# A change to a kernel

A Trainium2 kernel in raw Bass. Each change is traced through the code before it is run; then its result is given, and at the end why.

## The inputs

From the reference program:

~~~python
kernel_name = 'mk_gnn_preln_d4_gnn_r32_31e075'
~~~

The reference program's inputs, by name, type and shape:

~~~text
x: float32 [3125, 128]
src: int32 [50000]
dst: int32 [50000]
L0_gnn_W_lin: float32 [128, 128]
L0_gnn_W_agg: float32 [128, 128]
L1_gnn_W_l1: float32 [256, 128]
L1_gnn_b_l1: float32 [256]
L1_gnn_W_r1: float32 [256, 128]
L1_gnn_W_l2: float32 [256, 256]
L1_gnn_b_l2: float32 [256]
L1_gnn_W_r2: float32 [256, 256]
L1_gnn_res1_W: float32 [256, 128]
L1_gnn_res1_b: float32 [256]
L1_gnn_res2_W: float32 [256, 128]
L1_gnn_res2_b: float32 [256]
L1_gnn_fc1_W: float32 [256, 256]
L1_gnn_fc1_b: float32 [256]
L1_gnn_fc2_W: float32 [256, 256]
L1_gnn_fc2_b: float32 [256]
L1_gnn_fc3_W: float32 [128, 256]
L1_gnn_fc3_b: float32 [128]
L2_gnn_W_self: float32 [128, 128]
L2_gnn_b_self: float32 [128]
L2_gnn_W_nei: float32 [128, 128]
L2_gnn_b_nei: float32 [128]
L3_gnn_W: float32 [128, 128]
L3_gnn_W_self: float32 [128, 128]
L3_gnn_a_in: float32 [4, 64]
L3_gnn_a_out: float32 [4, 64]
L3_gnn_bias: float32 [128]
L3_gnn_ln_gamma: float32 [128]
L3_gnn_ln_beta: float32 [128]
~~~

## The kernel

This version passes the check below. Parts that the changes do not touch are left out, as marked.

~~~python
from contextlib import ExitStack
import numpy as np
import concourse.bass as bass
from concourse import mybir
F32 = mybir.dt.float32
F16 = mybir.dt.float16
BF16 = mybir.dt.bfloat16
I32 = mybir.dt.int32
ALU = mybir.AluOpType
ACT = mybir.ActivationFunctionType
AX_X = mybir.AxisListType.X
P = 128
N_NODES, N_EDGES, D = 3125, 50000, 128
TILES = -(-N_NODES // P)
NP_ = TILES * P
TAIL = N_NODES - (TILES - 1) * P
EP = 125
EC = N_EDGES // EP
GROUP = 8
CHUNKS = -(-(N_EDGES // P + TILES) // (2 * GROUP)) * 2 * GROUP
STEPS = CHUNKS // (2 * GROUP)
SLOTS = 2 * GROUP
QUAD = 4
GROUPS = 2 * STEPS
LAP = 4
LAPS = GROUPS // LAP
AHEAD_OH, AHEAD_T = 3, 2
BLK = 400
NBLK = NP_ // BLK
# ... lines 30 to 32 left out
SPLIT = 3
ROW_ATT = D + SPLIT * HEADS
RING1 = 3
NEG_BIG = -float(2.0 ** 100)
BANK = 512
DEG_COL = NP_
C_ID, C_TRI, C_TRII, C_IOTA, C_ONE, C_MASK = 0, 128, 256, 384, 384 + CHUNKS, 384 + CHUNKS + 128
C_PICK = C_MASK + 1
C_ALL = C_PICK + HEADS * P
_W = [("L0_lin", D), ("L0_agg", D), ("l1", H1), ("r1", H1), ("l2", 2 * H1), ("r2", 2 * H1), ("res1", H1),
      ("res2", H1), ("fc1", 2 * H1), ("fc2", 2 * H1), ("fc3", 2 * D), ("L2_self", D), ("L2_nei", D),
      ("L3_W", D), ("L3_self", D), ("L3_WT", D)]
W_AT = {}
# ... lines 46 to 54 left out
def linker(eng, sem):
    count = [0]
    def link(ins):
        count[0] += 1
        ins.then_inc(sem, 1)
        eng.wait_ge(sem, count[0])
    return link
def gnn_kernel(nc, edges, x_in, consts, weights, bias_cols, bias_rows, attn, out, dbg=None):
    with ExitStack() as ctx:
        def sb(name, shape, dt=F32):
            return ctx.enter_context(nc.sbuf_tensor(name, shape, dt))
        def sem(name):
            return ctx.enter_context(nc.semaphore(name))
        def dram(name, shape):
            return nc.dram_tensor(name, shape, F32, kind="Internal").ap()
        PS = ctx.enter_context(nc.psum_tensor("PS", [P, 8 * BANK], F32))
        cst = sb("cst", [P, C_ALL])
        ident, tri, tri_incl = cst[:, C_ID:C_ID + P], cst[:, C_TRI:C_TRI + P], cst[:, C_TRII:C_TRII + P]
        iota = cst[:, C_IOTA:C_IOTA + CHUNKS]
# ... lines 74 to 77 left out
        brow = sb("brow", [P, ROWS, D])
        x = sb("x", [P, TILES, D])
        h = sb("h", [P, TILES, D])
        hT = sb("hT", [P, NP_])
        big = sb("big", [P, 16000])
        rdeg = sb("rdeg", [P, NP_])
        idx = sb("idx", [P, 2, CHUNKS], I32)
        key = sb("key", [P, 2, CHUNKS])
        tile_off = sb("tile_off", [1, 2, CHUNKS], I32)
        tile_sel = sb("tile_sel", [TILES, 2, CHUNKS])
        G = sb("G", [P, SLOTS, D + SPLIT * HEADS])
        OH = sb("OH", [P, SLOTS, P])
        G_flat = G[:, :, :].rearrange("p s f -> p (s f)")
        narrow = [G[:, s, 0:D] for s in range(SLOTS)]
# ... lines 92 to 97 left out
        chunk_tile = sb("chunk_tile", [P, 2, CHUNKS])
# ... lines 99 to 107 left out
        comb = rdeg[:, :].rearrange("p (t f) -> p t f", t=TILES)
# ... lines 109 to 112 left out
        ring2 = big[:, 0:RING2 * GROUP * D].rearrange("p (b j f) -> p b j f", b=RING2, j=GROUP)
# ... lines 114 to 118 left out
        ex_rest = big[:, 6656:6656 + HEADS * CHUNKS].rearrange("p (h k) -> p h k", h=HEADS)
        sender = hT[:, 0:1664].rearrange("p (h k) -> p h k", h=HEADS)
        reset = hT[:, 1664:1664 + 2 * CHUNKS].rearrange("p (a k) -> p a k", a=2)
        eq = OH[:, :, :].rearrange("p s e -> p (s e)").bitcast(BF16).rearrange("p (g j e) -> p g j e", g=LAP, j=GROUP)
        OHb = OH[:, :, :].bitcast(BF16)[:, :, 0:P]
        idxbuf = sb("idxbuf", [P, 2, GROUP], I32)
        score_buf = sb("score_buf", [P, 2, GROUP, SPLIT * HEADS], BF16)
        exs = sb("exs", [P, 2, GROUP, SPLIT * HEADS], BF16)
        idxbuf1 = sb("idxbuf1", [P, RING1, GROUP], I32)
        zeros = sb("zeros", [P, BANK], BF16)
        st = sb("st", [P, 8, TILES])
        eps = sb("eps", [P, 2])
        masks = big[0:EP, 0:TILES * EC // 2].bitcast(BF16)
        scan = big[0:EP, TILES * EC // 2:TILES * EC // 2 * 3]
# ... lines 133 to 141 stand in the diff
        cnt_i = sb("cnt_i", [P, 2, TILES], I32)
        col = sb("col", [TILES, 4])
# ... lines 144 to 157 stand in the diff
        T_att = [dram(f"T_att{d}", [NP_, D + SPLIT * HEADS]) for d in range(2)]
        spill = [dram(f"spill{d}", [P, CHUNKS * D]) for d in range(2)]
        loaded_edges = sem("loaded_edges")
        loaded_consts = sem("loaded_consts")
        loaded_x = sem("loaded_x")
        loaded_w = sem("loaded_w")
# ... lines 164 to 169 stand in the diff
        counts_summed = sem("counts_summed")
        chunks_ready = sem("chunks_ready")
        chunks_summed = sem("chunks_summed")
        bounds_ready = sem("bounds_ready")
        tiles_summed = sem("tiles_summed")
        where_ready = sem("where_ready")
        perm_used = sem("perm_used")
        perm_done = sem("perm_done")
        sorted_ready = sem("sorted_ready")
# ... lines 179 to 186 left out
        var_ready = sem("var_ready")
        std_ready = sem("std_ready")
        h_ready = sem("h_ready")
        hT_summed = sem("hT_summed")
        hT_ready = sem("hT_ready")
# ... lines 192 to 195 left out
        wx_ready = sem("wx_ready")
# ... lines 197 to 227 left out
        er_ready = sem("er_ready")
        arg_ready = sem("arg_ready")
        ex_ready = sem("ex_ready")
        scaled_ready = sem("scaled_ready")
        den_ready = sem("den_ready")
# ... lines 233 to 238 stand in the diff
        PASS_GROUPS = EC // U
        def place_dve(v, d, pause):
            k_i, o_i = e_i[:, 1 - d, :], e_i[:, d, :]
            a, b, lo, hi = (sort_v[:, i, :] for i in range(4))
            dve_link(v.tensor_scalar(ev_i[:, 0, :], k_i, 7, None, ALU.arith_shift_right))
            dve_link(v.tensor_copy(tl, ev_i[:, 0, :]))
            m3 = masks.rearrange("p (t j) -> p t j", t=TILES)
            s3 = scan.rearrange("p (t j) -> p t j", t=TILES)
            dve_link(v.tensor_tensor(m3, iota[0:EP, 0:TILES].unsqueeze(2).to_broadcast([EP, TILES, EC]),
                                     tl.unsqueeze(1).to_broadcast([EP, TILES, EC]), ALU.is_equal))
# ... lines 249 to 251 left out
            end, n, before, first = (cnt[0:EP, i, :] for i in range(4))
            dve_link(v.tensor_copy(end, s3[:, :, EC - 1]))
            v.tensor_copy(before[:, 1:TILES], end[:, 0:TILES - 1])
            dve_link(v.memset(before[:, 0:1], 0.0))
            v.tensor_tensor(n, end, before, ALU.subtract).then_inc(counts_ready, 1)
# ... lines 257 to 261 left out
            dve_link(v.tensor_tensor(before, PS[0:EP, EARLIER:EARLIER + TILES], before, ALU.subtract))
# ... lines 263 to 267 left out
            dve_link(v.tensor_tensor(col[:, 2:3], col[:, 1:2], col[:, 0:1], ALU.subtract))
# ... lines 269 to 272 left out
            dve_link(v.scalar_tensor_tensor(tile_sel[:, d, :], past, neg_mask[0:TILES, :], since, ALU.mult, ALU.add))
            v.wait_ge(tiles_summed, d + 1)
            v.tensor_copy(chunk_tile[:, d, :], PS[:, TILE_AT:TILE_AT + CHUNKS])
            dve_link(v.tensor_copy(tile_off[0:1, d, :], PS[0:1, TILE_AT:TILE_AT + CHUNKS]))
            dve_link(v.tensor_tensor_scan(cnt[:, 4, :], totb, totb, 0.0, ALU.add, ALU.max))
            dve_link(v.tensor_tensor(cnt[:, 3, :], cnt[:, 4, :], totb, ALU.subtract))
            dve_link(v.tensor_scalar(first, first, float(P), -1.0, ALU.mult, ALU.add))
            dve_link(v.tensor_tensor(first, first, before, ALU.add))
            dve_link(v.tensor_tensor(s3, s3, first.unsqueeze(2).to_broadcast([EP, TILES, EC]), ALU.add))
            pause(3)
            dve_link(v.tensor_tensor(s3, s3, m3, ALU.mult))
            pause(4)
            dve_link(v.tensor_reduce(tl, scan.rearrange("p (t j) -> p j t", t=TILES), AX_X, ALU.add))
            pause(5)
            dve_link(v.tensor_copy(ev_i[:, 0, :], tl))
            dve_link(v.tensor_scalar(ev_i[:, 1, :], ev_i[:, 0, :], 7, None, ALU.arith_shift_right))
            dve_link(v.tensor_scalar(ev_i[:, 2, :], ev_i[:, 0, :], P - 1, None, ALU.bitwise_and))
            dve_link(v.tensor_copy(a, ev_i[:, 1, :]))
            dve_link(v.tensor_copy(b, ev_i[:, 2, :]))
            dve_link(v.tensor_scalar(ev_i[:, 1, :], k_i, P - 1, None, ALU.bitwise_and))
            dve_link(v.tensor_scalar(ev_i[:, 2, :], o_i, 256.0, 1.0, ALU.mult, ALU.add))
            dve_link(v.tensor_tensor(ev_i[:, 0, :], ev_i[:, 1, :], ev_i[:, 2, :], ALU.add))
            dve_link(v.tensor_scalar(ev_i[:, 1, :], ev_i[:, 0, :], 1023, None, ALU.bitwise_and))
# ... lines 296 to 318 stand in the diff
                     skip_group_check=True)
        def decode_dve(v, d, lo, hi):
            dve_link(v.scalar_tensor_tensor(cmp_i[:, 0, :], hi, 1024.0, lo, ALU.mult, ALU.add))
# ... lines 322 to 342 stand in the diff
            t.matmul(PS[:, COUNT:COUNT + TILES], ones[0:EP, :], n, start=True, stop=True)
            t.matmul(PS[0:EP, EARLIER:EARLIER + TILES], tri[0:EP, 0:EP], n, start=True, stop=True)
            t.matmul(PS[0:TILES, TOTAL:TOTAL + 1], n, ones[0:EP, 0:1], start=True, stop=True).then_inc(counts_summed, 1)
            t.wait_ge(chunks_ready, d + 1)
            t.matmul(PS[0:TILES, UPTO:UPTO + 1], tri_incl[0:TILES, 0:TILES], col[:, 0:1],
                     start=True, stop=True).then_inc(chunks_summed, 1)
            t.wait_ge(bounds_ready, d + 1)
            t.matmul(PS[:, TILE_AT:TILE_AT + CHUNKS], ones[0:TILES - 1, :], scan_cmp[0:TILES - 1, 0, :],
                     start=True, stop=True).then_inc(tiles_summed, 1)
        STEP_GROUPS = 4
        BEHIND = (STEPS - PASS_GROUPS // STEP_GROUPS, 1)
        def base(r):
            return r * STEPS
        def round_act(a, r, d):
            def step(i, half, first):
                if r or not first:
                    a.wait_ge(used[half], base(r) + i)
                c = bass.ds(i * SLOTS + half * GROUP, GROUP)
                a.copy(idxbuf[:, half, :], idx[:, d, c]).then_inc(idx_ready, 1)
            for half in range(2):
                step(0, half, True)
            with a.Fori(1, STEPS) as i:
                for half in range(2):
                    step(i, half, False)
        def round_pool(p, r, table, slots):
            def step(i):
                for half in range(2):
                    p.wait_ge(idx_ready, 2 * (base(r) + i) + half + 1)
                    p.sem_inc(gathers_begun)
                    for j in range(GROUP):
                        s = half * GROUP + j
                        p.indirect_dma_start(out=slots[s], out_offset=None, in_=table[:, :],
                                             in_offset=bass.IndirectOffsetOnAxis(ap=idxbuf[:, half, j:j + 1], axis=0)) \
                            .then_inc(landed[s], 16)
            with p.Fori(0, STEPS) as i:
                step(i)
        def one_hots(v, r, d, i, half, first=False):
            if r or not first:
                v.wait_ge(used[half], base(r) + i)
            c = bass.ds(i * SLOTS + half * GROUP, GROUP)
            v.tensor_tensor(OH[:, half * GROUP:(half + 1) * GROUP, :],
                            iota[:, 0:P].unsqueeze(1).to_broadcast([P, GROUP, P]),
                            key[:, d, c].unsqueeze(2).to_broadcast([P, GROUP, P]), ALU.is_equal).then_inc(oh_ready, 1)
        def round_dve(v, r, d, begin=1):
# ... lines 387 to 389 left out
            last = STEPS
            if r < 2:
                last = BEHIND[r] + PASS_GROUPS // STEP_GROUPS
                with v.Fori(BEHIND[r], last) as i:
                    for half in range(2):
# ... lines 395 to 408 stand in the diff
                else:
                    decode_dve(v, 1, lo_keep, payload)
        def load_tiles(t, d, c):
            regs = [t.alloc_register(f"off{j}_{nc.next_id()}") for j in range(GROUP)]
            t.load(regs, tile_off[0:1, d, c])
            return [t.snap(g, min_val=0, max_val=TILES - 1) for g in regs]
        def clear_psum(t):
            for k in range(7):
                t.matmul(PS[:, k * BANK:(k + 1) * BANK], zeros[:, 0:P], zeros[:, 0:BANK], start=True, stop=False,
                         skip_group_check=True)
        def add_to(t, where, lhsT, rhs):
            return t.matmul(where, lhsT, rhs, start=False, stop=True, skip_group_check=True)
        def round_pe(t, r, d, degrees):
            clear_psum(t)
            def step(i, behind):
                for half in range(2):
                    tiles = load_tiles(t, d, bass.ds(i * SLOTS + half * GROUP, GROUP))
                    t.wait_ge(oh_ready, 2 * (base(r) + i) + half + 1)
                    for j in range(GROUP):
                        s = half * GROUP + j
                        t.wait_ge(landed[s], 16 * (base(r) + i + 1))
                        last = add_to(t, PS[:, bass.ds(tiles[j] * P, P)], G[:, s, 0:D], OH[:, s, :])
                        if degrees:
                            last = add_to(t, PS[:, bass.ds(tiles[j] + DEG_COL, 1)], OH[:, s, :], ones[:, 0:1])
                    last.then_inc(used[half], 1)
# ... lines 434 to 440 stand in the diff
                    step(i, False)
                place_pe(t, 1)
                begin = 2
# ... lines 444 to 450 stand in the diff
                    step(i, True)
            if begin < STEPS:
                with t.Fori(begin, STEPS) as i:
                    step(i, False)
            for half in range(2):
                t.wait_ge(used[half], base(r + 1))
            t.drain().then_inc(round_done, 1)
        def wide_pe(t, r, d):
            clear_psum(t)
            with t.Fori(0, STEPS) as i:
                for half in range(2):
                    tiles = load_tiles(t, d, bass.ds(i * SLOTS + half * GROUP, GROUP))
                    t.wait_ge(oh_ready, 2 * (base(r) + i) + half + 1)
                    for q in range(2):
                        t.wait_ge(added, i * SLOTS + half * GROUP + q * QUAD + 1)
                        for j in range(q * QUAD, (q + 1) * QUAD):
                            s = half * GROUP + j
                            t.wait_ge(landed[s], 16 * (base(r) + i + 1))
                            at = 7 * BANK + (j % QUAD) * P
                            last = t.matmul(PS[:, at:at + P], wide[s][:, D:], OH[:, s, :], start=True, stop=True)
                        last.then_inc(chunks_here, 1)
                        for j in range(q * QUAD, (q + 1) * QUAD):
                            s = half * GROUP + j
                            last = add_to(t, PS[:, bass.ds(tiles[j] * P, P)], wide[s][:, 0:D], OH[:, s, :])
# ... lines 475 to 478 left out
        def wide_dve(v, r, d):
            acc = agg2T[:, 1, :]
            v.memset(acc, 0.0).then_inc(added, 1)
            def add(i, half):
                tiles = load_tiles(v, d, bass.ds(i * SLOTS + half * GROUP, GROUP))
                for q in range(2):
                    v.wait_ge(chunks_here, 4 * i + 2 * half + q + 1)
                    for j in range(q * QUAD, (q + 1) * QUAD):
                        v.wait_ge(added, i * SLOTS + half * GROUP + j + 1)
                        where = acc[:, bass.ds(tiles[j] * P, P)]
                        at = 7 * BANK + (j % QUAD) * P
                        v.tensor_tensor(where, where, PS[:, at:at + P], ALU.add).then_inc(added, 1)
            for half in range(2):
                one_hots(v, r, d, 0, half)
            with v.Fori(0, STEPS - 1) as i:
# ... lines 494 to 498 left out
            v.wait_ge(added, CHUNKS + 1)
            dve_link(v.tensor_tensor(acc, acc, rdeg[:, :], ALU.mult))
        def bc(a, n):
            return a.unsqueeze(2).to_broadcast([P, a.shape[1], n])
        def norm_dve(v, n, relu):
            src = x if relu else h
            dve_link(v.tensor_reduce(st[:, 0, :], src[:, :, :], AX_X, ALU.add))
            dve_link(v.tensor_scalar(st[:, 0, :], st[:, 0, :], 1.0 / D, None, ALU.mult))
            dve_link(v.tensor_tensor(h[:, :, :], src[:, :, :], bc(st[:, 0, :], D), ALU.subtract))
            dve_link(v.tensor_tensor(scr, h[:, :, :], h[:, :, :], ALU.mult))
            v.tensor_reduce(st[:, 1, :], scr, AX_X, ALU.add).then_inc(var_ready, 1)
            v.wait_ge(std_ready, n + 1)
            dve_link(v.reciprocal(st[:, 3, :], st[:, 2, :]))
            if relu:
                v.scalar_tensor_tensor(h[:, :, :], h[:, :, :], 0.0, bc(st[:, 3, :], D), ALU.max, ALU.mult) \
# ... lines 514 to 519 stand in the diff
        def transposes_pe(t, src_of, sem_):
            for k in range(TILES):
                last = t.transpose(PS[:, k * P:(k + 1) * P], src_of(k), ident)
            last.then_inc(sem_, 1)
        def node_major(t, pairs, sem_):
            for k in range(TILES):
# ... lines 526 to 529 left out
        def wt(name, c=0, width=P):
            at = W_AT[name] + c
            return W[:, at:at + width]
        def agg_dve(v, r, dst, degrees, exact_one):
            v.wait_ge(round_done, r + 1)
            if degrees:
                n = degrees - 1
                deg = PS[:, DEG_COL:DEG_COL + TILES]
                if exact_one:
                    dve_link(v.tensor_scalar(st[:, 4, :], deg, 1.0, None, ALU.max))
                else:
                    dve_link(v.tensor_scalar(st[:, 4, :], deg, 1e-12, None, ALU.add))
                dve_link(v.reciprocal(st[:, 5, :], st[:, 4, :]))
                dve_link(v.tensor_copy(dst, PS[:, 0:NP_]))
                v.tensor_tensor(h[:, :, :], ident.unsqueeze(1).to_broadcast([P, TILES, P]), bc(st[:, 5, :], P),
                                ALU.mult).then_inc(diag_ready, 1)
                v.wait_ge(rdeg_summed, n + 1)
                dve_link(v.tensor_copy(rdeg[:, :], PS[:, 0:NP_]))
                v.tensor_tensor(dst, dst, rdeg[:, :], ALU.mult).then_inc(agg_ready, 1)
            else:
                v.tensor_tensor(dst, PS[:, 0:NP_], rdeg[:, :], ALU.mult).then_inc(agg_ready, 1)
        def rdeg_pe(t, n):
            t.wait_ge(diag_ready, n)
            hf = h[:, :, :].rearrange("p t f -> p (t f)")
            for a0 in range(0, NP_, BANK):
                a1 = min(a0 + BANK, NP_)
                last = t.matmul(PS[:, a0:a1], ones, hf[:, a0:a1], start=True, stop=True)
            last.then_inc(rdeg_summed, 1)
        def ps2(bank):
            return PS[:, bank * BANK:(bank + 2) * BANK].rearrange("p (c n) -> p c n", c=2)[:, :, 0:BLK]
        def lin_pe(t, bank, terms, sem_=None):
            for ob in range(2):
                o = PS[:, (bank + ob) * BANK:(bank + ob) * BANK + BLK]
                for n, (name, c, rhs) in enumerate(terms):
                    last = t.matmul(o, wt(name, c * H1 + ob * P), rhs, start=(n == 0), stop=(n == len(terms) - 1))
            if sem_ is not None:
                last.then_inc(sem_, 1)
        def elu_act(a, n, X, bname):
            a.wait_ge(lin_ready, n)
            for ob in range(2):
                last = a.activation(blk[:, X, 0, ob, :], PS[:, (2 * X + ob) * BANK:(2 * X + ob) * BANK + BLK], ACT.Exp,
                                    bias=bcol[:, BCOL[bname] + ob:BCOL[bname] + ob + 1])
            last.then_inc(exp_ready, 1)
        def elu_dve(v, n, X, bname, dest, res=None):
            v.wait_ge(exp_ready, n)
            e, o = blk[:, X, 0, :, :], blk[:, X, 1, :, :]
            for ob in range(2):
                last = v.tensor_scalar(o[:, ob, :], PS[:, (2 * X + ob) * BANK:(2 * X + ob) * BANK + BLK],
# ... lines 578 to 580 left out
            if res is None:
# ... lines 582 to 585 left out
            for ob in range(2):
                at = (4 + 2 * X + ob) * BANK
                c = BCOL[res[0]] + ob
                last = v.scalar_tensor_tensor(dest[:, ob, :], PS[:, at:at + BLK], bcol[:, c:c + 1], e[:, ob, :],
# ... lines 590 to 592 left out
        def cols(i, X):
            return bass.ds(i * (2 * BLK) + X * BLK, BLK)
        def sage1_pe(t):
            with t.Fori(0, PAIRS) as i:
# ... lines 597 to 599 left out
        def chain_pe(t):
            with t.Fori(0, PAIRS) as i:
# ... lines 602 to 614 left out
        def sage1_act(a):
            with a.Fori(0, PAIRS) as i:
                for X in range(2):
                    elu_act(a, 2 * i + 1 + X, X, "b_l1")
        def chain_act(a):
            with a.Fori(0, PAIRS) as i:
# ... lines 621 to 623 left out
        def sage1_dve(v):
            with v.Fori(0, PAIRS) as i:
                for X in range(2):
                    elu_dve(v, 2 * i + 1 + X, X, "b_l1", h1T[:, :, cols(i, X)])
        def chain_dve(v):
            with v.Fori(0, PAIRS) as i:
# ... lines 630 to 635 left out
        def top_act(a, r, d):
            def indices(i, half, spills=None):
                c = bass.ds(i * SLOTS + half * GROUP, GROUP)
# ... lines 639 to 642 left out
            def step(i, more):
                for half in range(2):
# ... lines 645 to 647 left out
                    at = (4 + 2 * half) * BANK
# ... lines 649 to 658 left out
        def late_top_act(a, r, d):
# ... lines 660 to 665 left out
            def take(i, half):
                a.wait_ge(sT_summed, 2 * (STEPS * d + i) + half + 1)
                bank = PS[0:SPLIT * HEADS, (4 + 2 * half) * BANK:(5 + 2 * half) * BANK].bitcast(BF16)
                a.copy(sT[0:SPLIT * HEADS, half * GROUP:(half + 1) * GROUP, :],
                       bank.rearrange("p (j e) -> p j e", j=GROUP)).then_inc(sT_ready, 1)
# ... lines 671 to 679 left out
        def top_pe(t, r, d):
            with t.Fori(0, STEPS) as i:
                for half in range(2):
                    n = 2 * (STEPS * d + i) + half
                    at = (4 + 2 * half) * BANK
                    if d == 1:
                        t.wait_ge(scores_brought, 2 * i + half + 1)
                        bank = PS[0:SPLIT * HEADS, at:at + BANK].bitcast(BF16)
# ... lines 688 to 697 left out
                    for j in range(GROUP):
                        s = half * GROUP + j
                        bank = (j % 4) * BANK
                        t.wait_ge(reduced, n * GROUP + j + 1)
                        t.matmul(PS[:, bank:bank + BANK], OHb[:, s, :],
                                 big_id[:, :].unsqueeze(1).to_broadcast([P, HEADS, P]), start=True, stop=False,
                                 skip_group_check=True)
# ... lines 705 to 708 left out
                    t.nop().then_inc(used[half], 1)
# ... lines 710 to 712 left out
        def top_dve(v, r, d):
            with v.Fori(0, STEPS) as i:
                for half in range(2):
# ... lines 716 to 722 left out
                    for j in range(GROUP):
                        v.wait_ge(masked_ready, n * GROUP + j + 1)
                        bank = (j % 4) * BANK
# ... lines 726 to 730 left out
        def guard_dve(v, d):
# ... lines 732 to 757 left out
            v.nop().then_inc(mrb_ready, 1)
# ... lines 759 to 766 left out
            def take(i, b):
# ... lines 768 to 770 left out
                at = (4 + b % 2) * BANK
# ... lines 772 to 789 left out
        def guard_pe(t, d):
            t.wait_ge(reduced, 4 + CHUNKS * (d + 1))
# ... lines 792 to 797 left out
            def turn(i, b):
# ... lines 799 to 801 left out
                bank = PS[:, (b % LAP) * BANK:(b % LAP + 1) * BANK].bitcast(BF16)
# ... lines 803 to 805 left out
            def take(i, b):
# ... lines 807 to 809 left out
                for j in range(GROUP):
                    at = (4 + b % 2) * BANK + 24 * j
# ... lines 812 to 825 left out
        def guard_act(a, d):
            for half in range(2):
                a.wait_ge(spilled[half], 16 * STEPS)
            with a.Fori(0, LAPS) as i:
                for b in range(LAP):
# ... lines 831 to 833 left out
                    bank = PS[:, b * BANK:(b + 1) * BANK].bitcast(BF16)
                    a.copy(ohT[:, b, :, :], bank.rearrange("p (j e) -> p j e", j=GROUP)).then_inc(ohT_ready, 1)
            a.wait_ge(arg_ready, d + 1)
            a.activation(ex, ex, ACT.Exp).then_inc(ex_ready, 1)
        def spill_sp(sp, r, d):
            with sp.Fori(0, STEPS) as i:
                for half in range(2):
# ... lines 841 to 843 left out
                    sp.dma_start(spill[d][:, c].rearrange("p (j f) -> p j f", j=GROUP),
                                 G[:, half * GROUP:(half + 1) * GROUP, 0:D]).then_inc(spilled[half], 16)
            for half in range(2):
                sp.wait_ge(spilled[half], 16 * STEPS)
        def ahead_pool(p, r, d):
            p.wait_ge(self_summed, 1)
            def gather(i, b, first=False):
# ... lines 851 to 854 left out
                p.wait_ge(idx_copied, i * RING1 + b + 1)
                p.sem_inc(gathers_begun)
# ... lines 857 to 860 left out
            def send(i, b):
                p.wait_ge(landed1[b], 16 * GROUP * (i + 1))
                g = i * RING1 + b
                p.tensor_copy(sE[d][:, bass.ds(g * GROUP, GROUP), :], ring1[:, b, :, D:]).then_inc(scores_here, 1)
                p.wait_ge(scores_here, g + 1)
                p.sem_inc(spills_begun)
                p.dma_start(spill[d][:, bass.ds(g * (GROUP * D), GROUP * D)].rearrange("p (j f) -> p j f", j=GROUP),
                            ring1[:, b, :, 0:D]).then_inc(spilled1[b], 16)
# ... lines 869 to 883 left out
        def back_sp(sp, d):
            if d == 1:
                for b in range(RING1):
                    sp.wait_ge(spilled1[b], 16 * (GROUPS // RING1 + (b < GROUPS % RING1)))
# ... lines 888 to 894 left out
        def weighted_dve(v, d):
# ... lines 896 to 902 left out
            v.nop().then_inc(exb_ready, 1)
            with v.Fori(0, LAPS) as i:
                for b in range(RING2):
# ... lines 906 to 908 left out
                    c = bass.ds((i * RING2 + b) * GROUP, GROUP)
                    v.tensor_tensor(OH[:, half * GROUP:(half + 1) * GROUP, :],
                                    iota[:, 0:P].unsqueeze(1).to_broadcast([P, GROUP, P]),
                                    key[:, d, c].unsqueeze(2).to_broadcast([P, GROUP, P]), ALU.is_equal) \
# ... lines 913 to 915 left out
                    v.tensor_tensor(g, g, ex[:, :, c].rearrange("p h k -> p k h").unsqueeze(3)
                                    .to_broadcast([P, GROUP, HEADS, HD]), ALU.mult).then_inc(scaled_ready, 1)
        def weighted_act(a, d):
            with a.Fori(0, LAPS) as i:
                for b in range(RING2):
                    a.wait_ge(oh_third, GROUPS * d + RING2 * i + b + 1)
                    half = b % 2
                    c = bass.ds((i * RING2 + b) * GROUP, GROUP)
                    a.copy(exs[:, half, :, :].rearrange("p j (s h) -> p s h j", s=SPLIT), exb[:, :, :, c])
                    a.copy(OHw[:, half, :, :], OH[:, half * GROUP:(half + 1) * GROUP, :]).then_inc(oh_cast, 1)
        def weighted_pe(t, d):
            clear_psum(t)
            with t.Fori(0, LAPS) as i:
                for b in range(RING2):
                    c = bass.ds((i * RING2 + b) * GROUP, GROUP)
# ... lines 931 to 933 left out
                    for j in range(GROUP):
                        s = (b % 2) * GROUP + j
                        add_to(t, PS[:, bass.ds(tiles[j] * P, P)], OH[:, s, :], ring2[:, b, j, :])
                    t.wait_ge(oh_cast, n + 1)
                    for j in range(GROUP):
                        at = bass.ds(tiles[j] * (SPLIT * HEADS) + DEG_COL, SPLIT * HEADS)
                        last = add_to(t, PS[:, at], OHw[:, b % 2, j, :], exs[:, b % 2, j, :])
# ... lines 941 to 943 left out
        def weighted_out_dve(v, d):
# ... lines 945 to 950 left out
            dve_link(v.reciprocal(rden[:, 1, :], den))
            hv = h[:, :, :].rearrange("p t (h f) -> p (t h) f", h=HEADS)
            dve_link(v.tensor_tensor(hv, PS[:, 0:NP_].rearrange("p (n f) -> p n f", f=HD),
                                     rden[:, 1, :].unsqueeze(2).to_broadcast([P, n, HD]), ALU.mult))
            dve_link(v.tensor_tensor(comb, comb, h[:, :, :], ALU.add))
            v.nop().then_inc(den_ready, 1)
# ... lines 957 to 962 left out
        landed1 = [sem(f"landed1_{b}") for b in range(RING1)]
        spilled1 = [sem(f"spilled1_{b}") for b in range(RING1)]
# ... lines 965 to 972 left out
        table = {n: sem(f"table_{n}") for n in ("h0", "h1", "g", "h2", "att")}
# ... lines 974 to 977 left out
        rowsum = sb("rowsum", [P, D])
# ... lines 979 to 981 left out
        def _(sp):
            sp.dma_start(e_i[:, :, :], edges.rearrange("k (p j) -> p k j", p=EP)).then_inc(loaded_edges, 16)
            sp.dma_start(cst[:, :], consts).then_inc(loaded_consts, 16)
            sp.wait_ge(x_cleared, 1)
            with sp.Fori(0, TILES - 1) as i:
                sp.dma_start(x[:, bass.ds(i, 1), :].rearrange("p t f -> p (t f)"), x_in[bass.ds(i * P, P), :]) \
                    .then_inc(loaded_x, 16)
            sp.dma_start(x[0:TAIL, TILES - 1, :], x_in[(TILES - 1) * P:N_NODES, :]).then_inc(loaded_x, 16)
            sp.dma_start(W[:, :], weights).then_inc(loaded_w, 16)
            sp.dma_start(bcol[:, :], bias_cols).then_inc(loaded_b, 16)
            sp.dma_start(brow[:, :, :], bias_rows.unsqueeze(0).to_broadcast([P, ROWS, D])).then_inc(loaded_b, 16)
            sp.dma_start(attn_sb[:, :], attn).then_inc(loaded_b, 16)
            sp.wait_ge(h_ready, 1)
            sp.dma_start(table_rows("h0"), h[:, :, :]).then_inc(table["h0"], 16)
            sp.wait_ge(h_ready, 2)
            sp.dma_start(table_rows("h1"), h[:, :, :]).then_inc(table["h1"], 16)
            sp.wait_ge(h1_ready, 1)
            sp.dma_start(table_rows("g")[:, :, 0:D], h[:, :, :]).then_inc(table["g"], 16)
            sp.wait_ge(h1_ready, 2)
            sp.dma_start(table_rows("g")[:, :, D:], h1N).then_inc(table["g"], 16)
            sp.wait_ge(h_ready, 3)
            sp.dma_start(table_rows("h2"), h[:, :, :]).then_inc(table["h2"], 16)
            sp.wait_ge(proj_ready, 1)
            sp.wait_ge(parts_ready, 1)
            for d in range(2):
                rows = T_att[d].rearrange("(t p) f -> p t f", p=P)
                sp.dma_start(rows[:, :, 0:D], h[:, :, :]).then_inc(table["att"], 16)
                sp.dma_start(rows[:, :, D:], parts[:, d, :, :]).then_inc(table["att"], 16)
# ... lines 1010 to 1015 left out
            sp.dma_start(out[(TILES - 1) * P:N_NODES, :], x[0:TAIL, TILES - 1, :]).then_inc(stored, 16)
            sp.wait_ge(stored, 32)
        @block.gpsimd
        def _(p):
            p.memset(x[:, TILES - 1, :], 0.0).then_inc(x_cleared, 1)
# ... lines 1021 to 1026 stand in the diff
            p.wait_ge(table["att"], 64)
            round_pool(p, 4, T_att[0], [G[:, s, :] for s in range(SLOTS)])
# ... lines 1029 to 1046 stand in the diff
            dve_link(v.tensor_scalar(bcol_m1[:, :], bcol[:, :], -1.0, None, ALU.add))
            dve_link(v.tensor_tensor(rowsum[:, :], brow[:, ROW["L2_self"], :], brow[:, ROW["L2_nei"], :], ALU.add))
            def row(a):
                return a.unsqueeze(1).to_broadcast([P, TILES, D])
            ps3 = PS[:, 0:NP_].rearrange("p (t f) -> p t f", t=TILES)
            for half in range(2):
# ... lines 1053 to 1056 left out
            place_dve(v, 1, between)
# ... lines 1058 to 1060 left out
            dve_link(v.tensor_reduce(st[:, 6, :], h[:, :, :], AX_X, ALU.add))
            v.nop().then_inc(sumsq_ready, 1)
            v.wait_ge(len_ready, 1)
            dve_link(v.tensor_scalar(st[:, 7, :], st[:, 7, :], 1e-12, None, ALU.max))
            dve_link(v.reciprocal(st[:, 6, :], st[:, 7, :]))
            dve_link(v.tensor_tensor(h[:, :, :], ps3, bc(st[:, 6, :], D), ALU.mult))
            dve_link(v.tensor_tensor(x[:, :, :], x[:, :, :], h[:, :, :], ALU.add))
            norm_dve(v, 1, True)
            v.wait_ge(hT_ready, 2)
            round_dve(v, 1, 0)
            agg_dve(v, 1, aggT, 0, True)
            v.sem_inc(act_done, 2)
# ... lines 1073 to 1082 left out
            norm_dve(v, 2, True)
            v.wait_ge(hT_ready, 3)
# ... lines 1085 to 1089 left out
            norm_dve(v, 3, True)
            v.wait_ge(hT_ready, 4)
            v.wait_ge(score_summed, 1)
            dve_link(v.tensor_copy(score[:, :, :], PS[:, 7 * BANK:7 * BANK + TILES * SC]
                                   .rearrange("p (t c) -> p t c", t=TILES)))
            for d in range(2):
# ... lines 1096 to 1098 left out
                for k in range(SPLIT):
# ... lines 1100 to 1102 left out
                    if k < SPLIT - 1:
                        dve_link(v.tensor_tensor(left, rest, part, ALU.subtract))
                        rest = left
            v.nop().then_inc(parts_ready, 1)
# ... lines 1107 to 1110 left out
            v.nop().then_inc(self_ready, 1)
# ... lines 1112 to 1114 left out
            v.sem_inc(reduced, 4)
            v.sem_inc(er_ready, 2)
# ... lines 1117 to 1123 left out
            norm_dve(v, 4, False)
            dve_link(v.tensor_tensor(h[:, :, :], h[:, :, :], row(brow[:, ROW["gamma"], :]), ALU.mult))
# ... lines 1126 to 1128 left out
        def _(t):
            t.wait_ge(loaded_consts, 16)
            t.wait_ge(zeros_ready, 1)
            t.wait_ge(loaded_w, 16)
            t.wait_ge(loaded_b, 48)
            t.matmul(PS[:, 7 * BANK:7 * BANK + SC], wt("L3_WT"), attn_sb[:, :], start=True, stop=True) \
                .then_inc(wx_summed, 1)
            def h_tile(k):
                return h[:, k, :]
            t.wait_ge(h_ready, 1)
            transposes_pe(t, h_tile, hT_summed)
            t.wait_ge(hT_ready, 1)
# ... lines 1141 to 1146 stand in the diff
            t.wait_ge(agg_ready, 1)
            node_major(t, [(hT, wt("L0_lin")), (aggT, wt("L0_agg"))], out0_summed)
            t.wait_ge(h_ready, 2)
            transposes_pe(t, h_tile, hT_summed)
            t.wait_ge(hT_ready, 2)
            round_pe(t, 1, 0, False)
# ... lines 1153 to 1164 left out
            node_major(t, [(agg2T[:, 0, :], wt("fc3", 0)), (agg2T[:, 1, :], wt("fc3", D))], fc3_summed)
            t.wait_ge(h_ready, 3)
            transposes_pe(t, h_tile, hT_summed)
            t.wait_ge(hT_ready, 3)
            t.wait_ge(sorted_ready, 2)
# ... lines 1170 to 1173 left out
            t.wait_ge(h_ready, 4)
            transposes_pe(t, h_tile, hT_summed)
            t.wait_ge(hT_ready, 4)
            t.wait_ge(wx_ready, 1)
            for k in range(TILES):
                last = t.matmul(PS[:, 7 * BANK + k * SC:7 * BANK + (k + 1) * SC], hT[:, k * P:(k + 1) * P], Wx[:, :],
# ... lines 1180 to 1185 left out
            for d in range(2):
                for hd in range(HEADS):
                    at = (d * HEADS + hd) * P
                    last = t.transpose(PS[0:TILES, at:at + P], score[:, :, 8 * d + HEADS + hd], ident)
            last.then_inc(rT_summed, 1)
            t.wait_ge(rT_ready, 1)
            t.sem_inc(turned, LAP)
            t.sem_inc(er_summed, LAP)
            t.sem_inc(weighed, RING2)
# ... lines 1195 to 1200 left out
        @block.scalar
        def _(a):
            def copy_hT(n):
                a.wait_ge(hT_summed, n)
                a.copy(hT[:, :], PS[:, 0:NP_]).then_inc(hT_ready, 1)
            a.wait_ge(wx_summed, 1)
# ... lines 1207 to 1212 stand in the diff
            a.activation(h[:, :, :], PS[:, 0:NP_].rearrange("p (t f) -> p t f", t=TILES), ACT.Square) \
                .then_inc(square_ready, 1)
            a.wait_ge(sumsq_ready, 1)
            a.activation(st[:, 7, :], st[:, 6, :], ACT.Sqrt).then_inc(len_ready, 1)
            norm_act(a, 1)
            copy_hT(2)
            round_act(a, 1, 0)
# ... lines 1220 to 1224 left out
            round_act(a, 2, 0)
# ... lines 1226 to 1228 left out
            act_link(a.activation(scr, scr, ACT.Exp, scale=-1.0))
            a.activation(scr, scr, ACT.Ln, bias=1.0).then_inc(log_ready, 1)
            norm_act(a, 2)
            copy_hT(3)
            a.wait_ge(sorted_ready, 2)
            round_act(a, 3, 1)
            norm_act(a, 3)
            copy_hT(4)
            a.wait_ge(rT_ready, 1)
            a.sem_inc(ohT_ready, LAP)
# ... lines 1239 to 1243 left out
def pack_consts():
# ... lines 1245 to 1248 left out
    c[:, C_IOTA:C_IOTA + CHUNKS] = np.arange(CHUNKS)
# ... lines 1250 to 1266 left out
def pack_bias_cols(g):
    names = {"b_l1": "b_l1", "b_l2": "b_l2", "res1": "res1_b", "res2": "res2_b", "fc1": "fc1_b", "fc2": "fc2_b"}
    c = np.zeros((P, B_ALL), np.float32)
    for n, at in BCOL.items():
        c[:, at:at + 2] = g("L1_gnn_" + names[n]).reshape(2, P).T
# ... lines 1272 to 1279 left out
def kernel(**inp):
# ... lines 1281 to 1286 left out
    arrays = {"edges": np.stack([g("src"), g("dst")]), "x_in": g("x"), "consts": pack_consts(),
# ... lines 1288 to 1291 left out
    out = nc.dram_tensor("out", [N_NODES, D], F32, kind="ExternalOutput").ap()
# ... lines 1293 to 1295 left out
~~~

## The check

Each version is built for the chip and then run in the instruction-level simulator with its race detector on. The run must end, and the outputs must be finite and agree with the reference within bounds. A version can fail by a data race, a semaphore race, a deadlock, NaN or inf, wrong values, a read of memory that it has not written, or a refusal by the build. The simulator fills memory that was never written with NaN and refuses most reads of bytes that still belong to an earlier tile.

## Change 1, to the kernel above

~~~diff
--- before.py
+++ after.py
@@ -133,9 +133,6 @@
         scan_cmp = big[0:TILES, 15000:15000 + 2 * CHUNKS].rearrange("p (a b) -> p a b", a=2)
         cmp_i = big[:, 2048:2048 + 2 * CHUNKS].bitcast(I32).rearrange("p (a b) -> p a b", a=2)
         e_i = sb("e_i", [EP, 2, EC], I32)
-        h_cols = h[0:EP, :, :].rearrange("p t f -> p (t f)")
-        ev_i = h_cols[:, 0:3 * EC].bitcast(I32).rearrange("p (a b) -> p a b", a=3)
-        tl = h_cols[:, 3 * EC:4 * EC]
         sort_v = big[0:EP, 0:4 * EC].rearrange("p (a b) -> p a b", a=4)
         lo_keep = big[:, 4 * EC:4 * EC + CHUNKS]
         cnt = sb("cnt", [P, 6, TILES])
@@ -144,14 +141,22 @@
         col_i = sb("col_i", [TILES, 2], I32)
         iota_h = sb("iota_h", [P, CHUNKS], F16)
         U = 5
-        work = sb("work", [P, max(U * (CHUNKS + 2 * P), 8 * BLK)])
+        U0 = 4
+        ACT_COLS = 3
+        work = sb("work", [P, max(U * (CHUNKS + P), RING1 * GROUP * ROW_ATT)])
+        ev_i = work[0:EP, 0:3 * EC].bitcast(I32).rearrange("p (a b) -> p a b", a=3)
+        tl = work[0:EP, 3 * EC:4 * EC]
+        A0 = [m[0:EP, g * U0 * CHUNKS // 2:(g + 1) * U0 * CHUNKS // 2].bitcast(F16).rearrange("p (j c) -> p j c", j=U0)
+              for m in (G_flat, OH[:, :, :].rearrange("p s e -> p (s e)")) for g in range(2)]
+        B0 = work[0:EP, 0:4 * U0 * P].bitcast(F16).rearrange("p (g j k c) -> p g j k c", g=4, j=U0, k=2)
+        eq0 = work[0:EP, 4 * U0 * P:6 * U0 * P].bitcast(F16).rearrange("p (g j c) -> p g j c", g=4, j=U0)
         W_flat = W[:, 0:CHUNKS * SPLIT * HEADS // 2]
         sE = [a.bitcast(BF16).rearrange("p (k c) -> p k c", c=SPLIT * HEADS)
               for a in (h[:, :, :].rearrange("p t f -> p (t f)")[:, 0:CHUNKS * SPLIT * HEADS // 2], W_flat)]
         ring1 = work[:, 0:RING1 * GROUP * ROW_ATT].rearrange("p (b j f) -> p b j f", b=RING1, j=GROUP)
         OHw = G_flat[:, 0:GROUP * P].bitcast(BF16).rearrange("p (g j e) -> p g j e", g=2, j=GROUP)
         A = work[0:EP, 0:U * CHUNKS].bitcast(F16).rearrange("p (g j c) -> p g j c", g=2, j=U)
-        B = work[0:EP, U * CHUNKS:U * (CHUNKS + 2 * P)].bitcast(F16).rearrange("p (g j k c) -> p g j k c", g=2, j=U, k=2)
+        B = work[0:EP, U * CHUNKS:U * (CHUNKS + P)].bitcast(F16).rearrange("p (g j c) -> p g j c", g=2, j=U)
         wide = [(G_flat if s < GROUP else work)[:, s % GROUP * H1:(s % GROUP + 1) * H1] for s in range(SLOTS)]
         blk = work[:, 0:8 * BLK].rearrange("p (x o c n) -> p x o c n", x=2, o=2, c=2)
         T = {n: dram(f"T_{n}", [NP_, w]) for n, w in (("h0", D), ("h1", D), ("g", H1), ("h2", D))}
@@ -164,6 +169,12 @@
         loaded_b = sem("loaded_b")
         dve_step = sem("dve_step")
         act_step = sem("act_step")
+        pool_step = sem("pool_step")
+        eq_ready = sem("eq_ready")
+        payload_ready = sem("payload_ready")
+        perm0_used = sem("perm0_used")
+        placed = sem("placed")
+        rstd_ready = sem("rstd_ready")
         zeros_ready = sem("zeros_ready")
         x_cleared = sem("x_cleared")
         counts_ready = sem("counts_ready")
@@ -233,6 +244,7 @@
         x_final = sem("x_final")
         stored = sem("stored")
         dve_link = linker(nc.vector, dve_step)
+        pool_link = linker(nc.gpsimd, pool_step)
         act_link = linker(nc.scalar, act_step)
         block = ctx.enter_context(nc.Block())
         COUNT, EARLIER, TOTAL, UPTO, TILE_AT = 7 * BANK, 7 * BANK + TILES, 7 * BANK + 50, 7 * BANK + 51, 7 * BANK + 96
@@ -296,23 +308,18 @@
             dve_link(v.tensor_scalar(ev_i[:, 2, :], ev_i[:, 0, :], 10, None, ALU.arith_shift_right))
             dve_link(v.tensor_copy(lo, ev_i[:, 1, :]))
             dve_link(v.tensor_copy(hi, ev_i[:, 2, :]))
-        def where_group(v, n, g, at, payloads, first=False):
-            if not first:
-                v.wait_ge(perm_used, n - 1)
+        def where_group(v, n, g, at, k):
+            v.wait_ge(perm_used, n + 1)
             for j in range(U):
                 c = bass.ds(at + j, 1)
                 v.tensor_scalar(A[:, g, j, :], iota_h[0:EP, :], sort_v[:, 0, c], None, ALU.is_equal)
-                for k in payloads:
-                    last = v.tensor_scalar(B[:, g, j, k, :], iota_h[0:EP, 0:P], sort_v[:, 1, c], sort_v[:, 2 + k, c],
-                                           ALU.is_equal, ALU.mult)
+                last = v.tensor_scalar(B[:, g, j, :], iota_h[0:EP, 0:P], sort_v[:, 1, c], sort_v[:, 2 + k, c],
+                                       ALU.is_equal, ALU.mult)
             last.then_inc(where_ready, 1)
-        def perm_group(t, n, g, payloads, bank):
+        def perm_group(t, n, g):
             t.wait_ge(where_ready, n + 1)
             for j in range(U):
-                for k in payloads:
-                    at = (bank + k) * BANK
-                    last = t.matmul(PS[:, at:at + CHUNKS], B[:, g, j, k, :], A[:, g, j, :], start=False, stop=True,
-                                    skip_group_check=True)
+                last = add_to(t, PS[:, 7 * BANK:7 * BANK + CHUNKS], B[:, g, j, :], A[:, g, j, :])
             last.then_inc(perm_used, 1)
         def clear_bank(t, k):
             t.matmul(PS[:, k * BANK:k * BANK + CHUNKS], zeros[:, 0:P], zeros[:, 0:CHUNKS], start=True, stop=False,
@@ -322,21 +329,49 @@
             dve_link(v.tensor_scalar(idx[:, d, :], cmp_i[:, 0, :], 8, None, ALU.arith_shift_right))
             dve_link(v.tensor_scalar(cmp_i[:, 1, :], cmp_i[:, 0, :], 255, None, ALU.bitwise_and))
             v.tensor_scalar(key[:, d, :], cmp_i[:, 1, :], -1.0, None, ALU.add).then_inc(sorted_ready, 1)
+        LAPS0 = EC // (4 * U0)
         def permute_dve(v):
-            for g in range(2):
-                where_group(v, g, g, g * U, (0, 1), first=True)
-            with v.Fori(1, PASS_GROUPS // 2) as i:
-                for g in range(2):
-                    where_group(v, 2 * i + g, g, (2 * i + g) * U, (0, 1))
-            v.wait_ge(perm_used, PASS_GROUPS)
+            def group(i, g, first=False):
+                if not first:
+                    v.wait_ge(perm0_used, 4 * i + g - 3)
+                for j in range(U0):
+                    c = bass.ds((4 * i + g) * U0 + j, 1)
+                    v.tensor_scalar(A0[g][:, j, :], iota_h[0:EP, :], sort_v[:, 0, c], None, ALU.is_equal)
+                    if j < ACT_COLS:
+                        last = v.tensor_scalar(eq0[:, g, j, :], iota_h[0:EP, 0:P], sort_v[:, 1, c], None, ALU.is_equal)
+                    else:
+                        for k in range(2):
+                            last = v.tensor_scalar(B0[:, g, j, k, :], iota_h[0:EP, 0:P], sort_v[:, 1, c],
+                                                   sort_v[:, 2 + k, c], ALU.is_equal, ALU.mult)
+                last.then_inc(eq_ready, 1)
+            for g in range(4):
+                group(0, g, True)
+            with v.Fori(1, LAPS0) as i:
+                for g in range(4):
+                    group(i, g)
+            v.wait_ge(perm0_used, 4 * LAPS0)
             dve_link(v.tensor_copy(lo_keep, PS[:, 4 * BANK:4 * BANK + CHUNKS]))
             decode_dve(v, 0, lo_keep, PS[:, 5 * BANK:5 * BANK + CHUNKS])
+        def permute_act(a):
+            with a.Fori(0, LAPS0) as i:
+                for g in range(4):
+                    a.wait_ge(eq_ready, 4 * i + g + 1)
+                    for j in range(ACT_COLS):
+                        for k in range(2):
+                            c = bass.ds((4 * i + g) * U0 + j, 1)
+                            last = a.activation(B0[:, g, j, k, :], eq0[:, g, j, :], ACT.Copy, scale=sort_v[:, 2 + k, c])
+                    last.then_inc(payload_ready, 1)
         def permute_pe(t):
             for k in (4, 5):
                 clear_bank(t, k)
-            with t.Fori(0, PASS_GROUPS // 2) as i:
-                for g in range(2):
-                    perm_group(t, 2 * i + g, g, (0, 1), 4)
+            with t.Fori(0, LAPS0) as i:
+                for g in range(4):
+                    t.wait_ge(payload_ready, 4 * i + g + 1)
+                    for j in range(U0):
+                        for k in range(2):
+                            at = (4 + k) * BANK
+                            last = add_to(t, PS[:, at:at + CHUNKS], B0[:, g, j, k, :], A0[g][:, j, :])
+                    last.then_inc(perm0_used, 1)
         def place_pe(t, d):
             t.wait_ge(counts_ready, d + 1)
             n = cnt[0:EP, 1, :]
@@ -395,14 +430,14 @@
                         one_hots(v, r, d, i, half)
                         for g in range(2):
                             n = (i - BEHIND[r]) * STEP_GROUPS + 2 * half + g
-                            where_group(v, PASS_GROUPS * (r + 1) + n, g, n * U, (r,))
+                            where_group(v, PASS_GROUPS * r + n, g, n * U, r)
                 begin = last
             if begin < STEPS:
                 with v.Fori(begin, STEPS) as i:
                     for half in range(2):
                         one_hots(v, r, d, i, half)
             if r < 2:
-                v.wait_ge(perm_used, PASS_GROUPS * (r + 2))
+                v.wait_ge(perm_used, 2 + PASS_GROUPS * (r + 1))
                 payload = PS[:, 7 * BANK:7 * BANK + CHUNKS]
                 if r == 0:
                     dve_link(v.tensor_copy(lo_keep, payload))
@@ -434,7 +469,7 @@
                     if behind:
                         for g in range(2):
                             n = (i - BEHIND[r]) * STEP_GROUPS + 2 * half + g
-                            perm_group(t, PASS_GROUPS * (r + 1) + n, g, (r,), 7 - r)
+                            perm_group(t, PASS_GROUPS * r + n, g)
             begin = 0
             if r == 0:
                 with t.Fori(0, 2) as i:
@@ -444,7 +479,7 @@
             if r < 2:
                 with t.Fori(begin, BEHIND[r]) as i:
                     step(i, False)
-                t.wait_ge(where_ready, PASS_GROUPS * (r + 1) + 1)
+                t.wait_ge(where_ready, PASS_GROUPS * r + 1)
                 clear_bank(t, 7)
                 begin = BEHIND[r] + PASS_GROUPS // STEP_GROUPS
                 with t.Fori(BEHIND[r], begin) as i:
@@ -514,6 +549,22 @@
                     .then_inc(h_ready, 1)
             else:
                 dve_link(v.tensor_tensor(h[:, :, :], h[:, :, :], bc(st[:, 3, :], D), ALU.mult))
+        def first_norm(p):
+            halves = rdeg[:, :].rearrange("p (t f) -> p t f", t=TILES)
+            def fold(src, out):
+                w = D // 2
+                while w > 1:
+                    pool_link(p.tensor_tensor(halves[:, :, 0:w], src[:, :, 0:w], src[:, :, w:2 * w], ALU.add))
+                    src, w = halves, w // 2
+                return p.tensor_tensor(out, src[:, :, 0:1], src[:, :, 1:2], ALU.add)
+            pool_link(fold(x, st[:, 0:1, :].rearrange("p a t -> p t a")))
+            pool_link(p.tensor_scalar(st[:, 0, :], st[:, 0, :], 1.0 / D, None, ALU.mult))
+            pool_link(p.tensor_tensor(h[:, :, :], x[:, :, :], bc(st[:, 0, :], D), ALU.subtract))
+            pool_link(p.tensor_tensor(halves, h[:, :, :], h[:, :, :], ALU.mult))
+            fold(halves, st[:, 1:2, :].rearrange("p a t -> p t a")).then_inc(var_ready, 1)
+            p.wait_ge(rstd_ready, 1)
+            pool_link(p.tensor_scalar(h[:, :, :], h[:, :, :], 0.0, None, ALU.max))
+            p.tensor_tensor(h[:, :, :], h[:, :, :], bc(st[:, 3, :], D), ALU.mult).then_inc(h_ready, 1)
         def norm_act(a, n):
             a.wait_ge(var_ready, n + 1)
             a.activation(st[:, 2, :], st[:, 1, :], ACT.Sqrt, bias=eps[:, 0:1], scale=1.0 / D).then_inc(std_ready, 1)
@@ -1021,6 +1072,8 @@
             p.memset(zeros[:, :], 0.0)
             p.memset(sT[:, :, :], 0.0)
             p.memset(eps[:, :], 1e-5).then_inc(zeros_ready, 1)
+            p.wait_ge(loaded_x, 16 * TILES)
+            first_norm(p)
             for r, name in enumerate(("h0", "h1", "g", "h2")):
                 p.wait_ge(table[name], 32 if name == "g" else 16)
                 round_pool(p, r, T[name], wide if name == "g" else narrow)
@@ -1029,18 +1082,19 @@
             ahead_pool(p, 5, 1)
         @block.vector
         def _(v):
+            v.wait_ge(zeros_ready, 1)
             v.wait_ge(loaded_edges, 16)
             v.wait_ge(loaded_consts, 16)
             dve_link(v.tensor_copy(iota_h[:, :], iota))
             dve_link(v.tensor_copy(ident_b[:, :], ident))
             dve_link(v.tensor_scalar(big_id[:, :], ident, NEG_BIG, None, ALU.mult))
             dve_link(v.tensor_copy(pick[:, :, :], cst[:, C_PICK:C_ALL].rearrange("p (h m) -> p h m", h=HEADS)))
-            v.wait_ge(loaded_x, 16 * TILES)
-            v.wait_ge(zeros_ready, 1)
-            norm_dve(v, 0, True)
-            v.wait_ge(hT_ready, 1)
-            v.wait_ge(table["h0"], 16)
-            place_dve(v, 0, lambda k: None)
+            def invert(k):
+                if k == 5:
+                    v.wait_ge(std_ready, 1)
+                    v.reciprocal(st[:, 3, :], st[:, 2, :]).then_inc(rstd_ready, 1)
+            place_dve(v, 0, invert)
+            v.nop().then_inc(placed, 1)
             permute_dve(v)
             v.wait_ge(sorted_ready, 1)
             v.wait_ge(loaded_b, 48)
@@ -1141,6 +1195,7 @@
             t.wait_ge(wx_ready, 1)
             place_pe(t, 0)
             permute_pe(t)
+            t.sem_inc(perm_used, 2)
             t.wait_ge(sorted_ready, 1)
             round_pe(t, 0, 0, True)
             rdeg_pe(t, 1)
@@ -1207,6 +1262,8 @@
             a.copy(Wx[:, :], PS[:, 7 * BANK:7 * BANK + SC]).then_inc(wx_ready, 1)
             norm_act(a, 0)
             copy_hT(1)
+            a.wait_ge(placed, 1)
+            permute_act(a)
             a.wait_ge(sorted_ready, 1)
             round_act(a, 0, 0)
             a.wait_ge(out0_summed, 1)
~~~

### Trace

1. The hunks in order.
- Line 133: `ev_i` and `tl` leave `h`.
- Line 144: `work` is resized. `ev_i`, `tl`, `B0`, `eq0` are laid in `work`, `A0` in `G_flat` and `OH`, and `B` loses its k axis.
- Line 164: new semaphores `pool_step`, `eq_ready`, `payload_ready`, `perm0_used`, `placed`, `rstd_ready`.
- Line 233: `pool_link`.
- Line 296: `where_group` and `perm_group` handle one payload, in bank 7.
- Line 322: `permute_*` use four buffers, with ScalarE making part of `B0`, in banks 4 and 5.
- Lines 395, 434, 444: `perm_used` and `where_ready` values.
- Line 514: `first_norm` on GpSimd over `x`, `h`, `rdeg`, `st`.
- Line 1021: gpsimd calls it.
- Line 1029: vector drops norm 0 and the waits on `loaded_x`, `hT_ready` 1, `table["h0"]`. It runs `place_dve(v, 0, invert)` and increments `placed`.
- Line 1141: PE does `sem_inc(perm_used, 2)`.
- Line 1207: ScalarE runs `permute_act`.

2. Layout. CHUNKS is 416, EC 400, STEPS 26, PASS_GROUPS 80. `work` was at least 5*(416+256) = 3360 floats. HEADS stands in a left-out line, but the new maximum holds the 2720 floats of the first term and the whole of `ring1`. `blk` needs 3200; the `DEG_COL` use of 25*SPLIT*HEADS columns from column 128 of bank 6, with h divided into HEADS parts of a 128-wide row, fits HEADS = 4, which gives 24*140 = 3360. `B0` is floats 0..2047, or 4096 fp16 = 4*4*2*128. `eq0` is 2048..3071, or 2048 fp16 = 4*4*128. `A0[1]` and `A0[3]` end at float 1664, within `G_flat` (2240) and `OH` (2048). `B` ends at 2720. All sizes agree.

3. Four-buffer ring. LAPS0 = 400/16 = 25. Group n = 4i+g reuses the buffer of n-4.
- First reuse, i=1, g=0: `v.wait_ge(perm0_used, 4 * i + g - 3)` waits for 1, so group 0 has been multiplied.
- Middle, i=12, g=2: n=50 waits for 47, so group 46 is done.
- Last, i=24, g=3: n=99 waits for 96, so group 95 is done.
PE increments `perm0_used` only after `payload_ready`, so ScalarE's reads of `eq0` are finished too. ScalarE writes `B0` columns 0 to 2 after `eq_ready` n+1, and VectorE writes column 3. They are disjoint, and both precede `payload_ready`. The final wait is 100, which matches 25*4. This ring closes.

4. ScalarE's operands. `a.activation(B0[...], eq0[...], ACT.Copy, scale=sort_v[:, 2 + k, c])` has a [125,1] scale from SBUF. The Trainium skill's page "ScalarE: Activation LUTs" allows per-partition pointer scales and keeps copy in every set. Payloads stay below 1024, exact in fp16. `placed` is incremented by a nop, which by itself signals no completion. The last VectorE writes of `place_dve` are `dve_link`ed, so they are already waited for. That closes.

5. `perm_used` in the later passes. PE adds 2 first. Group 0 waits for 1 and group 1 for 2, both met by the 2. Group 2 waits for 3, which is 2 plus group 0. Group 79 waits for 80, which is 2+78, so group 77 is done. Group 80 waits for 81. The end wait for r=0 is `2 + PASS_GROUPS * (r + 1)` = 82, and for r=1 it is 162. These match the increments. Bank 7 is cleared again for r=1 only after `where_ready` reaches 81. That group follows VectorE's copy of the r=0 payload into `lo_keep`. No fault.

6. `first_norm`, the data. It waits `loaded_x` 400, where 25 DMAs add 16 each. The fold runs w = 64, 32, 16, 8, 4, 2, each step linked, then the sum at w=1. In-place sums read columns w..2w and write 0..w of the same partition, so no Q7 core needs another core's partitions. The last fold increments `var_ready` to 1. ScalarE's `norm_act(a, 0)` waits for that and raises `std_ready` to 1. Next comes `p.wait_ge(rstd_ready, 1)`, and only after it does `h_ready` become 1. No operand is in PSUM, so GpSimd may take them. With `ev_i` and `tl` moved, `place_dve` does not touch `h`, `x` or `rdeg` on its printed lines. The data side holds.

7. Who raises `rstd_ready`, and can it be reached? The only printed increment is in `invert`, under `if k == 5:`. `pause(5)` stands in `place_dve` after the `tl` reduction. That point comes after `v.wait_ge(tiles_summed, d + 1)`, which for d=0 is `tiles_summed` ≥ 1. So VectorE must see `tiles_summed` 1 before it can raise `rstd_ready`.

8. Who raises `tiles_summed`? Only `place_pe`, at its last matmul. What does PE do before `place_pe(t, 0)`? Its stream, whose lines are printed up to there, is: the waits for consts, zeros, weights and biases; the `wx_summed` matmul; `t.wait_ge(h_ready, 1)`; `transposes_pe(t, h_tile, hT_summed)`; `t.wait_ge(hT_ready, 1)`; `t.wait_ge(wx_ready, 1)`; `place_pe(t, 0)`. The hunk at 1141 leaves this order alone and adds a line only after `permute_pe`.

9. Can `h_ready` reach 1 by another way? `norm_dve(v, 0, True)` is removed. The next VectorE increment is in `norm_dve(v, 1, True)`, far after `place_dve(v, 0, ...)` in the same stream. The remaining increment is the last line of `first_norm`, behind `rstd_ready`. The waits form a circle:
- GpSimd in `first_norm` waits `rstd_ready` 1, to come from VectorE.
- VectorE in `place_dve` needs `tiles_summed` 1, from PE; it may stop earlier, in the left-out lines 257 to 261, for `counts_summed`, which also comes from `place_pe`.
- PE waits `h_ready` 1, from GpSimd.
Before the change, VectorE finished norm 0 before `place_dve`, so PE was past `h_ready` when the placement needed it.

10. Could ScalarE or SP break the circle? ScalarE completes `norm_act(a, 0)`, then stops in `copy_hT(1)` at `hT_summed` 1, from PE. SP, after the `attn` load, stops at `h_ready` 1. Neither raises any of the three semaphores. The reciprocal's input `std_ready` is available, but VectorE never reaches that instruction.

11. Before the stop, are there races? VectorE works on `iota_h`, `ev_i`, `masks`, `scan` and `cnt`. GpSimd works on `x`, `rdeg`, `h` and `st[:, 0:2]`. ScalarE reads `st[:, 1, :]` and writes `st[:, 2, :]` after `var_ready`. These are disjoint or ordered. PE has written only a piece of bank 7, which ScalarE copies after `wx_summed`. Nothing earlier fails in the printed lines.

12. Weighing. The ring, the counts and the layout hold. The circle GpSimd → VectorE → PE → GpSimd is certain on every schedule, because each wait sits in program order ahead of the increment the next one needs. It is met early, before the first placement completes. The forecast is a deadlock, with GpSimd at `rstd_ready`, PE at `h_ready` and VectorE in `place_dve`.

Verdict before the run: it deadlocks (chance of passing: 3 in 100).

### Result

The version deadlocked.

~~~text
DeadlockException: Deadlock detected!
simulate(): machine quiescent with 55 timeline(s) still parked — deadlock:
  core 0 I-275: parked on SemWait { wait: SyncWait { sync_type: semaphore, id: 112, ant_name: Some("rstd_ready"), wait_mode: sem_ge_imm, wait_value: Some(1), wait_reg: None }, receive_overhead_ns: 35 }
  core 0 I-4222: parked on SemWait { wait: SyncWait { sync_type: semaphore, id: 151, ant_name: Some("h_ready"), wait_mode: sem_ge_imm, wait_value: Some(1), wait_reg: None }, receive_overhead_ns: 29 }
~~~

## Trying a fix

Steps 7 to 10 found it: `rstd_ready` 1 is GpSimd's wait, and `h_ready` 1 matches PE's; other parked timelines are not shown. A repair must let `place_pe(t, 0)` run before PE waits `h_ready`, keeping the `wx_ready` wait ahead of bank 7's reuse. Both printed pauses before `pause(5)` also follow `tiles_summed`.

~~~diff
--- before.py
+++ after.py
@@ -1190,9 +1190,9 @@
             def h_tile(k):
                 return h[:, k, :]
+            t.wait_ge(wx_ready, 1)
+            place_pe(t, 0)
             t.wait_ge(h_ready, 1)
             transposes_pe(t, h_tile, hT_summed)
             t.wait_ge(hT_ready, 1)
-            t.wait_ge(wx_ready, 1)
-            place_pe(t, 0)
             permute_pe(t)
             t.sem_inc(perm_used, 2)
~~~

PE now produces `tiles_summed` without `h_ready`, so VectorE reaches `pause(5)`, GpSimd finishes `h`, and the transposes follow. ScalarE raises `wx_ready` before its norm, so no new circle appears. Placement stays in bank 7; the transposes write columns 0 to 3199, in banks 0 to 6. `hT_ready` still precedes the clears of banks 4 and 5. The risk is a hidden race in the new permutation or GpSimd norm, which the first run never reached; the printed orderings make it moderate. Chance of passing: 80 in 100.

The patched version passed the check.

The pass confirms that the circle is gone and that the new ring, counts and norm hold in the simulator; the patched version was not run on a chip. The patch cures the fault. The permutation's matmuls still wait for the whole GpSimd norm, as they did in the change itself. Waiting for `std_ready` and taking the reciprocal before `place_dve` would be another place, without the placement beside the statistics. Three corrections: a repair need not move `place_pe(t, 0)`, since that other place would also break the circle; SP also has `sp.wait_ge(h_ready, 1)`, so that parked line may be its own; and the first run did reach the GpSimd norm, up to `rstd_ready`.

## Why change 1 failed

The deciding rule is in the code: a queue passes a wait only when its increment has come, and here each increment stands behind the next queue's wait. In the kernel before the change, VectorE ran `norm_dve(v, 0, True)` before `place_dve`, so the norm did not depend on the placement. The same waits would hang a chip; no chip run was made.

The trace in hindsight. Steps 7 to 9 decided it, and they hold. VectorE's exact stopping place is not shown. The value HEADS = 4 in step 2 and the earlier stop in step 9 rest on left-out lines. The pass of the patched version supports the four-buffer ring, the `perm_used` counts and the layout in the simulator, since the repair leaves them unchanged; no run tested those hunks alone.

To carry over. When a change splits work between queues and puts one queue's increment inside another's routine, follow every wait ahead of that increment through each queue's program order, and check that none leads back to the result being produced.
